# A change to a kernel

A Trainium2 kernel in raw Bass. Each change is traced through the code before it is run; then its result is given, and at the end why.

## The inputs

From the reference program:

~~~python
kernel_name = 'mk_metaformer_d4_conv_nchw256_r4_b13ede'
~~~

The reference program's inputs, by name, type and shape:

~~~text
x: float32 [4, 64, 16, 16]
L0_conv_fc_w: float32 [64, 64]
L0_conv_fc_b: float32 [64]
L0_conv_dist_w: float32 [16, 64]
L0_conv_bn_gamma: float32 [64]
L0_conv_bn_beta: float32 [64]
L0_ffn_router_w: float32 [8, 64]
L0_ffn_w1: float32 [8, 682, 64]
L0_ffn_w2: float32 [8, 64, 682]
L0_ffn_w3: float32 [8, 682, 64]
L1_conv_Wq: float32 [64, 64]
L1_conv_Wk: float32 [16, 64]
L1_conv_Wv: float32 [16, 64]
L1_conv_gamma_q: float32 [64]
L1_conv_beta_q: float32 [64]
L1_conv_gamma_v: float32 [16]
L1_conv_beta_v: float32 [16]
L1_conv_pos_w: float32 [16, 1, 7, 7]
L1_conv_pos_b: float32 [16]
L1_ffn_Wr: float32 [64, 8]
L1_ffn_br: float32 [8]
L1_ffn_W1: float32 [8, 64, 128]
L1_ffn_b1: float32 [8, 128]
L1_ffn_W2: float32 [8, 128, 64]
L1_ffn_b2: float32 [8, 64]
L1_ffn_gamma: float32 [64]
L1_ffn_beta: float32 [64]
L2_conv_w_qkv: float32 [384, 64, 3, 3]
L2_conv_head_scale: float32 [8]
L2_conv_w_out: float32 [64, 128, 1, 1]
L2_conv_gamma: float32 [64]
L2_conv_beta: float32 [64]
L2_ffn_gate_w: float32 [64, 8]
L2_ffn_gate_b: float32 [8]
L2_ffn_w1: float32 [8, 64, 256]
L2_ffn_b1: float32 [8, 256]
L2_ffn_w2: float32 [8, 256, 64]
L2_ffn_b2: float32 [8, 64]
L3_conv_w_l: float32 [32, 64, 3, 3]
L3_conv_s_l: float32 [32]
L3_conv_o_l: float32 [32]
L3_conv_w_r: float32 [32, 64, 3, 3]
L3_conv_s_r: float32 [32]
L3_conv_o_r: float32 [32]
L3_conv_w_t: float32 [32, 64, 3, 3]
L3_conv_s_t: float32 [32]
L3_conv_o_t: float32 [32]
L3_conv_w_b: float32 [32, 64, 3, 3]
L3_conv_s_b: float32 [32]
L3_conv_o_b: float32 [32]
L3_conv_w2: float32 [64, 32, 3, 3]
L3_conv_s2: float32 [64]
L3_conv_o2: float32 [64]
L3_conv_w1: float32 [64, 64, 1, 1]
L3_conv_s1: float32 [64]
L3_conv_o1: float32 [64]
L3_ffn_W_gat: float32 [64, 16]
L3_ffn_att_src: float32 [4, 4]
L3_ffn_att_dst: float32 [4, 4]
L3_ffn_b_gat: float32 [16]
L3_ffn_ln_gamma: float32 [16]
L3_ffn_ln_beta: float32 [16]
L3_ffn_W1: float32 [4, 64, 128]
L3_ffn_b1: float32 [4, 128]
L3_ffn_W2: float32 [4, 128, 64]
L3_ffn_b2: float32 [4, 64]
L3_ffn_edge_index: int32 [2, 262144]
~~~

## The kernel

This version passes the check below. Parts that the changes do not touch are left out, as marked.

~~~python
from contextlib import ExitStack
import numpy as np
import concourse.bass as bass
from concourse import mybir
F32 = mybir.dt.float32
F32R = mybir.dt.float32r
F16 = mybir.dt.float16
I32 = mybir.dt.int32
ALU = mybir.AluOpType
ACT = mybir.ActivationFunctionType
AX = mybir.AxisListType
P = 128
# ... lines 13 to 22 left out
        self.sem, self.n, self.base = sem, 0, 0
# ... lines 24 to 37 left out
        sb = lambda name, shape: ctx.enter_context(nc.sbuf_tensor(name, shape, F32))
# ... lines 39 to 47 left out
        self.PS = ctx.enter_context(nc.psum_tensor("PS", [P, 8, HALF], F32))
    def sem(self, name):
        if name not in self.sems:
            self.sems[name] = self.nc.alloc_semaphore(name)
        return self.sems[name]
# ... lines 53 to 83 left out
def image_copy(eng, m, padded, b, low):
    src = m.PS[0:C, b // 2, (b % 2) * N:(b % 2 + 1) * N].rearrange("c (h w) -> c h w", h=HH)
    dst = padded[low * C:(low + 1) * C, b, 1 - low:1 - low + HH, 1:1 + WW]
    return eng.copy(dst, src) if b < 2 else eng.tensor_copy(dst, src)
def images_scalar(a, m, padded):
# ... lines 89 to 93 left out
    for b in range(2):
        for low in range(2):
            image_copy(a, m, padded, b, low).then_inc(m.sem("norm_first"), 1)
    a.copy(m.XT[0:C, 0:HALF], m.PS[0:C, 0, :]).then_inc(m.sem("norm_xt"), 1)
def images_vector(v, m, padded):
# ... lines 99 to 101 left out
    for b in range(2, B):
        for low in range(2):
            image_copy(v, m, padded, b, low).then_inc(m.sem("norm_second"), 1)
# ... lines 105 to 110 left out
        last = t.transpose(m.PS[0:C, j // 4, (j % 4) * P:(j % 4 + 1) * P], m.Xn[:, j, :], m.ident[:])
# ... lines 112 to 119 left out
        last = t.transpose(m.PS[0:C, j // 4, (j % 4) * P:(j % 4 + 1) * P], m.Xn[:, j, :], m.ident[:])
# ... lines 121 to 217 left out
FAR2 = float(np.nextafter(np.float32(100.0), np.float32(200.0)))
# ... lines 219 to 222 left out
        sb = lambda name, shape: ctx.enter_context(nc.sbuf_tensor("l0c_" + name, shape, F32))
# ... lines 224 to 414 left out
CHUNK = E0 * P
# ... lines 416 to 420 left out
ROUNDER = float(3 << 22)
class L0Weights:
    def __init__(self, nc, ctx, m):
        sb = lambda name, shape, dt=F32: ctx.enter_context(nc.sbuf_tensor("l0w_" + name, shape, dt))
# ... lines 425 to 427 left out
        self.rw, self.iota = sb("rw", [C, E0]), sb("iota", [P, T], F16)
    def sem(self, name):
        return self.m.sem("early_" + name)
    def load(self, sp, w):
# ... lines 432 to 435 left out
        for e in range(E0 // 2):
            for low in range(2):
                for k, name in enumerate(("l0_w1", "l0_w3")):
                    sp.dma_start(self.w13[low * C:(low + 1) * C, e, k, :], w[name][e + low * E0 // 2]).then_inc(S("w13"), 16)
# ... lines 440 to 444 left out
def l0_ffn_stage(nc, m, w, ew):
    with ExitStack() as ctx:
        sb = lambda name, shape, dt=F32: ctx.enter_context(nc.sbuf_tensor("l0f_" + name, shape, dt))
        before, ones, restart = sb("before", [P, P]), sb("ones", [P, P]), sb("restart", [P, E0, NB])
        first, after, begin = sb("first", [P, E0]), sb("after", [P, E0]), sb("begin", [P, CHUNKS])
# ... lines 450 to 458 left out
        tags = sb("tags", [P, NB, 32], F16)
        past, owner, owner32 = sb("past", [P, SPARE, E0 - 1]), sb("owner", [P, CHUNKS * E0]), sb("owner32", [1, SPARE], I32)
        own = sb("own", [P, CHUNKS * E0, E0])
        xh = sb("xh", [P, 2, NB, C], F16)
        dist, hot = sb("dist", [P, 4, CHUNK], F16), sb("hot", [P, 2, NB, CHUNK], F16)
        other = sb("other", [P, NB // 2, CHUNK], F16)
# ... lines 465 to 470 left out
        back = sb("back", [P, 4, T], F32R)
# ... lines 472 to 499 left out
        def _(g):
# ... lines 501 to 517 left out
            for n, (q, i, b) in enumerate(in_order):
# ... lines 519 to 522 left out
                g.tensor_scalar(back[:, n % 4, :], ew.iota[:], token[:, c, k, at:at + 1], None, ALU.is_equal).then_inc(S("back"), 1)
        @block.tensor
        def _(t):
# ... lines 526 to 536 left out
            def dispatch(c):
# ... lines 538 to 542 left out
                for j in range(NB):
                    t.wait_ge(S("hot"), NB * c + j + 1)
                    for x in [hot[:, c % 2, j]] + ([other[:, j // 2]] if two(c, j) else []):
                        for z in range(2):
                            for h in range(2):
                                n = width(c, h)
                                last = t.matmul(m.PS[h * C:(h + 1) * C, 7, 0:n], xh[:, z, j, :], x[:, h * HALF:h * HALF + n],
                                                start=(n_th == 0), stop=(j == NB - 1 and z == 1), skip_group_check=True, tile_position=(0, h * C))
                            n_th += 1
                last.then_inc(S("dispatch"), 1)
            def tag(c):
# ... lines 554 to 558 left out
                for j in range(NB):
                    for x in [hot[:, c % 2, j]] + ([other[:, j // 2]] if two(c, j) else []):
                        for k in range(4):
                            n = min(2 * P, BLOCKS * P - c * CHUNK - k * 2 * P)
                            last = t.matmul(m.PS[32 * k:32 * (k + 1), 7, 0:n], tags[:, j, :], x[:, 2 * P * k:2 * P * k + n],
                                            start=(n_th == 0), stop=(j == NB - 1), skip_group_check=True, tile_position=(0, 32 * k))
# ... lines 565 to 592 left out
            def down(r):
# ... lines 594 to 599 left out
                for k in (2 * u, 2 * u + 1):
                    n = HT[k][1]
                    for i in range(len(blocks(q))):
                        lhsT = ew.w2[0:n, q + i * E0 // 2, k, :] if q < 4 else w2r[0:n, (q - 4) % RINGW, i, k, :]
                        last = t.matmul(m.PS[i * C:(i + 1) * C, 6, q % 2 * P:(q % 2 + 1) * P], lhsT, hid[0:n, q % 2, i, k, :],
                                        start=(k == 0), stop=(k == NJ - 1), skip_group_check=True, tile_position=(0, i * C))
# ... lines 606 to 616 left out
            def combine(q, i):
# ... lines 618 to 622 left out
                for h in range(2):
                    last = t.matmul(m.PS[:, h, :], yhl[:, q % 2, i, :], back[:, n % 4, h * HALF:(h + 1) * HALF],
                                    start=(n == 0), stop=(n == BLOCKS - 1), skip_group_check=True)
# ... lines 626 to 656 left out
        def _(a):
# ... lines 658 to 661 left out
            def distance(i):
                c, j = divmod(i, NB)
                if i >= 4 and not two(*divmod(i - 4, NB)):
                    a.wait_ge(S("hot"), i - 3)
# ... lines 666 to 704 left out
        def _(v):
# ... lines 706 to 735 left out
            do(v.scalar_tensor_tensor(out=skip[:], in0=skip[:], scalar=float(P), in1=after[:], op0=ALU.mult, op1=ALU.add))
# ... lines 737 to 758 left out
            def mark_slots(i):
                c, j = divmod(i, NB)
                n = min(CHUNK, BLOCKS * P - c * CHUNK)
                if two(c, j):
                    go(v.tensor_scalar(other[:, j // 2, :], ew.iota[:], pos[:, 1, j:j + 1], None, ALU.is_equal))
                    v.tensor_scalar(hot[:, 0, j, :], ew.iota[:], pos[:, 0, j:j + 1], None, ALU.is_equal).then_inc(S("hot"), 1)
# ... lines 765 to 768 left out
                v.tensor_scalar(hot[:, c % 2, j, 0:n], dist[:, i % 4, 0:n], half_gap[:, c, j:j + 1], None, ALU.is_equal).then_inc(S("hot"), 1)
# ... lines 770 to 776 left out
            do(v.tensor_tensor(own[:], expert[:].unsqueeze(1).broadcast_to(pairs), over(owner[:], pairs), ALU.is_equal))
# ... lines 778 to 833 left out
def l1_conv_stage(nc, m, w):
    with ExitStack() as ctx:
        sb = lambda name, shape, dt=F32: ctx.enter_context(nc.sbuf_tensor("l1c_" + name, shape, dt))
# ... lines 837 to 873 left out
        def _(g):
# ... lines 875 to 879 left out
            for k, (whole, high, low) in enumerate(((raw7[:], hi7[:], lo7[:]), (raw[:, 0:2, :], hi[:, 0:2, :], lo[:, 0:2, :]))):
# ... lines 881 to 883 left out
                g.tensor_tensor(high, whole, nothing.broadcast_to(whole.shape), ALU.add).then_inc(S("hi"), 1)
                g.wait_ge(S("hi"), k + 1)
                g.tensor_tensor(low, whole, high, ALU.subtract).then_inc(S("split"), 1)
            g.wait_ge(S("high"), 1)
            g.tensor_tensor(lo[:, 2:7, :], raw[:, 2:7, :], hi[:, 2:7, :], ALU.subtract).then_inc(S("split"), 1)
        @block.tensor
        def _(t):
# ... lines 891 to 909 left out
            def picks(g):
                for h in range(HEADS1):
                    for f in range(2):
                        c = 2 * g + f
                        t.wait_ge(S("prod"), c * HEADS1 + h + 1)
                        last = t.matmul(m.PS[f * C:(f + 1) * C, 2, :], pick[:, h, g, :], prod[:, c * HEADS1 + h, :],
                                        start=(g == 0 and h == 0), stop=True, skip_group_check=True)
# ... lines 917 to 938 left out
        def _(a):
            high_scalar(a, m, xs)
            a.wait_ge(S("raw"), 96)
            a.copy(hi[:, 2:7, :], raw[:, 2:7, :]).then_inc(S("high"), 1)
# ... lines 943 to 1044 left out
CAP1 = float(-(-T * 5 // (4 * E1)))
def l1_ffn_stage(nc, m, w, codes):
    with ExitStack() as ctx:
        sb = lambda name, shape, dt=F32: ctx.enter_context(nc.sbuf_tensor("l1f_" + name, shape, dt))
# ... lines 1049 to 1093 left out
        def _(t):
# ... lines 1095 to 1125 left out
            for s in range(2):
                for j, (h, e) in enumerate(steps):
# ... lines 1128 to 1130 left out
                    last = t.matmul(m.PS[h * C:(h + 1) * C, (0, 6)[s], 0:N], w2g[:, 2 * h + s, e, :], hid[:, j, s * N:(s + 1) * N],
                                    start=(e == 0), stop=True, skip_group_check=True)
# ... lines 1133 to 1164 left out
        def _(v):
# ... lines 1166 to 1179 left out
            do(v.tensor_scalar(cap[:], m.PS[0:B, 4, 0:E1], float(T // B), None, ALU.mult))
# ... lines 1181 to 1227 left out
def l2_conv_stage(nc, m, w, codes):
    with ExitStack() as ctx:
        sb = lambda name, shape, dt=F32: ctx.enter_context(nc.sbuf_tensor("l2c_" + name, shape, dt))
# ... lines 1231 to 1441 left out
        def _(v):
# ... lines 1443 to 1457 left out
            for x in range(2):
                high = (row[:, 0:2], row[:, 0:3:2])[x]
                low = (row[:, 2:4], row[:, 1:4:2])[x]
                do(v.tensor_tensor(sign[:, x, 1:2], low[:, 0:1], low[:, 1:2], ALU.add))
                do(v.tensor_tensor(sign[:, x, 0:1], high[:, 0:1], high[:, 1:2], ALU.add))
# ... lines 1463 to 1517 left out
CAP2 = float(-(-T * 5 // (4 * E2)))
FLT_MAX = float(np.finfo(np.float32).max)
def l2_ffn_stage(nc, m, w, codes):
    with ExitStack() as ctx:
        sb = lambda name, shape, dt=F32: ctx.enter_context(nc.sbuf_tensor("l2f_" + name, shape, dt))
# ... lines 1523 to 1529 left out
        pick32, pick = sb("pick32", [E2, E2, C]), sb("pick", [E2, E2, C], F16)
        probT, ohT16 = sb("probT", [E2, T]), sb("ohT16", [E2, T], F16)
        ohT, one, count, ones = sb("ohT", [E2, T]), sb("one", [E2, T]), sb("count", [E2, T]), sb("ones", [E2, C])
# ... lines 1533 to 1545 left out
        digits = [(x, d) for x in range(2) for d in range(FINE)]
# ... lines 1547 to 1574 left out
        def _(t):
# ... lines 1576 to 1591 left out
            def downs(p):
# ... lines 1593 to 1596 left out
                for h in range(2):
                    last = t.matmul(m.PS[rows(h), 6 + e % 2, :], w2[:, e, j, :], hid[:, (2 * p + h) % R, :],
                                    start=(j == 0), stop=(j == 1), skip_group_check=True, tile_position=(0, h * C))
# ... lines 1600 to 1634 left out
            codes.hist_tensor(t, range(EVERY))
# ... lines 1636 to 1656 left out
        def _(v):
            do = lambda ins: m.dve_step(v, ins)
            norm_vector(v, m, 1e-5)
            codes.digits_vector(v)
            v.wait_ge(m.sem("norm_xt"), 2 * m.norms + 2)
            v.wait_ge(S("xs"), 1)
            v.tensor_tensor(xs[C:2 * C, :], m.XT[0:C, :], xs[0:C, :], ALU.subtract).then_inc(S("xs"), 1)
            codes.hot_vector(v, digits[0:12])
            v.wait_ge(S("logits"), 1)
            do(v.tensor_copy(prob[:, :, 0:E2], m.PS[:, 0, 0:NB * E2].rearrange("p (n e) -> p n e", n=NB)))
            softmax_vector(v, m, prob[:, :, 0:E2], P, NB, mx[:], "l2f", 1)
            top_mask_vector(v, m, prob, top8, mark, NB, E2, 1, E2)
            v.tensor_tensor(picked[:], mark[:, :, 0:E2], prob[:, :, 0:E2], ALU.mult).then_inc(S("picked"), 1)
            codes.hot_vector(v, digits[12:32])
            v.wait_ge(S("const"), 6)
            v.wait_ge(S("probT"), 1)
            v.tensor_scalar(ohT16[:], probT[:], 0.0, None, ALU.is_gt).then_inc(S("ohT16"), 1)
            codes.hot_vector(v, digits[32:44])
            def select(e):
                v.wait_ge(S("down"), 2 * e + 2)
                v.wait_ge(S("wide"), e + 1)
                v.copy_predicated(y[:], wide[:, e, :].bitcast(I32), m.PS[:, 6 + e % 2, :]).then_inc(S("y"), 1)
                v.wait_ge(S("y"), e + 1)
            for e in range(E2):
                select(e)
                if e < 2:
                    codes.hot_vector(v, digits[44 + 10 * e:54 + 10 * e])
                if e == 2:
                    do(v.tensor_scalar(ohT[:], probT[:], 0.0, None, ALU.is_gt))
                    do(v.tensor_tensor_scan(count[:], one[:], ohT[:], 0.0, ALU.mult, ALU.add))
                    v.scalar_tensor_tensor(out=count[:], in0=count[:], scalar=CAP2, in1=probT[:], op0=ALU.is_le, op1=ALU.mult).then_inc(S("kept"), 1)
            v.wait_ge(S("scale"), 1)
            do(v.tensor_tensor(y[:], y[:], m.PS[:, 2, :], ALU.add))
            do(v.tensor_tensor(y[:], y[:], m.PS[:, 3, :], ALU.mult))
            for j, (x, op) in enumerate(((None, None), (FLT_MAX, ALU.is_gt), (-FLT_MAX, ALU.is_lt))):
                if op is None:
                    do(v.tensor_tensor(flag[:], y[:], y[:], ALU.not_equal))
                else:
                    do(v.tensor_scalar(flag[:], y[:], x, None, op))
                ins = v.copy_predicated(y[:], flag[:], fill[:, j:j + 1].broadcast_to([P, HALF]))
                do(ins) if j < 2 else ins.then_inc(m.sem("y_ready"), 1)
            codes.folded_vector(v)
            back_vector(v, m, stacked=True)
    m.norms += 1
    m.backs += 1
MID = 32
EDGES = 262144
PER = EDGES // P
SEGS = 8
SEGW = T // SEGS
AGO = 2
SLOT = 6
T_BITS = T.bit_length() - 1
CODES = SEGW * T
NO_EDGE = -float(1 << 24)
OUTSIDE = float(2 * SEGS * CODES)
LAST = 16.5 * OUTSIDE
REST, FEW = 16, 8
ENDS = 32
LATE = 2
SLOTS = (ENDS + LATE) * 8
FINE = 32
SHARE = 4
EVERY = SLOTS // SHARE
HIST_BANK = 5
class Codes:
    def __init__(self, nc, ctx, m):
        sb = lambda name, shape, dt=F32: ctx.enter_context(nc.sbuf_tensor("l3k_" + name, shape, dt))
        self.m = m
        self.code, self.key = sb("code", [P, PER]), sb("key", [P, PER])
        self.rest, self.ends = sb("rest", [P, REST, 8]), sb("ends", [P, ENDS + LATE, 8])
        self.late = sb("late", [P, ENDS, 8])
        self.first = sb("first", [P, SEGS, 8])
        self.num, self.part, self.place = sb("num", [P, SEGS, 8], I32), sb("part", [P, 2, SEGS, 8], I32), sb("place", [P, 2, SEGS, 8])
        self.most, self.over = sb("most", [P, 2]), sb("over", [P, 3])
        self.top, self.rounds = sb("top", [1, 2]), sb("rounds", [1, 2], I32)
        self.diag, self.red, self.hist = sb("diag", [P, FINE, SHARE]), sb("red", [P, FINE]), sb("hist", [P, NB])
        self.ind, self.fold = sb("ind", [P, SHARE]), sb("fold", [P, FINE])
    def packing(self, nc, ctx):
        self.edge = ctx.enter_context(nc.sbuf_tensor("l3k_edge", [P, 2, PER], I32))
    def whole(self, nc, ctx):
        sb = lambda name, shape, dt: ctx.enter_context(nc.sbuf_tensor("l3k_" + name, shape, dt))
        self.slot, self.digit, self.digit16 = sb("slot", [P, SLOTS], I32), sb("digit", [P, 2, SLOTS], I32), sb("digit16", [P, 2, SLOTS], F16)
        self.hot = sb("hot", [P, 2, FINE, SLOTS], F16)
    def narrow(self, nc, ctx):
        self.spread = ctx.enter_context(nc.sbuf_tensor("l3k_spread", [P, SEGS, REST * 8], F32))
    def sem(self, name):
        return self.m.sem("l3k_" + name)
    def load(self, sp, w):
        for j in range(2):
            sp.dma_start(self.edge[:, j, :], w["edges"][j].rearrange("(p n) -> p n", p=P)).then_inc(self.sem("w"), 16)
    def code_vector(self, v):
        S, do, go, edge, code, key = self.sem, lambda ins: self.m.dve_step(v, ins), self.m.dve_step.go_on, self.edge, self.code, self.key
        v.wait_ge(S("w"), 32)
        do(v.tensor_scalar(code[:], edge[:, 1, :], float(T - 1), OUTSIDE, ALU.subtract, ALU.mult))
        do(v.scalar_tensor_tensor(out=code[:], in0=edge[:, 1, :], scalar=1.0, in1=code[:], op0=ALU.add, op1=ALU.max))
        do(v.tensor_scalar(key[:], edge[:, 0, :], float(T - 1), float(T), ALU.min, ALU.mult))
        do(v.tensor_tensor(code[:], code[:], key[:], ALU.add))
        do(v.tensor_scalar(key[:], edge[:, 0, :], float(T - 1), LAST, ALU.is_ge, ALU.mult))
        do(v.tensor_tensor(key[:], code[:], key[:], ALU.subtract))
    def rest_vector(self, v):
        do, go, key = lambda ins: self.m.dve_step(v, ins), self.m.dve_step.go_on, self.key
        kept = self.kept[:]
        do(v.scalar_tensor_tensor(out=kept, in0=key[:], scalar=float(SEGS * CODES), in1=key[:], op0=ALU.is_le, op1=ALU.mult))
        for g in range(REST):
            go(v.max(self.rest[:, g, :], kept[:, g * (PER // REST):(g + 1) * (PER // REST)]))
        do(v.scalar_tensor_tensor(out=key[:], in0=key[:], scalar=float(SEGS * CODES) - LAST, in1=self.code[:], op0=ALU.is_le, op1=ALU.mult))
        do(v.tensor_reduce(self.over[:, 0:1], self.rest[:, :, 7:8], AX.XY, ALU.max))
    def group(self, g):
        return self.key[:, g * (PER // ENDS):(g + 1) * (PER // ENDS)]
    def next_vector(self, v, groups):
        step = self.m.dve_step
        for g in groups:
            step.go_on(v.match_replace(out=self.group(g), in_to_replace=self.ends[:, g, :], in_values=self.group(g), imm_value=NO_EDGE))
        v.wait_ge(step.sem, step.n)
    def ends_vector(self, v, groups, kept):
        step = self.m.dve_step
        for g in groups:
            step.go_on(v.max(kept[:, g, :], self.group(g)))
        v.wait_ge(step.sem, step.n)
    def digits_vector(self, v):
        do, go, flat = lambda ins: self.m.dve_step(v, ins), self.m.dve_step.go_on, self.ends[:].rearrange("p g k -> p (g k)")
        every = ENDS // LATE
        for g in range(LATE):
            go(v.max(self.ends[:, ENDS + g, :], self.late[:, g * every:(g + 1) * every, :].rearrange("p g k -> p (g k)")))
        v.wait_ge(self.m.dve_step.sem, self.m.dve_step.n)
        do(v.tensor_reduce(self.over[:, 1:2], self.ends[:, ENDS:, 7:8], AX.XY, ALU.max))
        do(v.tensor_scalar(self.slot[:], flat, float((T - 1) * T + 1), -1.0, ALU.subtract, ALU.max))
        do(v.tensor_scalar(self.digit[:, 0, :], self.slot[:], FINE.bit_length() - 1, None, ALU.arith_shift_right))
        do(v.tensor_scalar(self.digit[:, 1, :], self.slot[:], FINE - 1, None, ALU.bitwise_and))
        do(v.tensor_copy(self.digit16[:], self.digit[:]))
    def hot_vector(self, v, digits):
        for x, d in digits:
# ... lines 1790 to 1798 stand in the diff
        S, do, go, m = self.sem, lambda ins: self.m.dve_step(v, ins), self.m.dve_step.go_on, self.m
        grid = m.ident[:].rearrange("p (d c) -> p d c", c=SHARE)
        do(v.tensor_reduce(self.ind[:], grid.rearrange("p d c -> p c d"), AX.X, ALU.add))
        do(v.tensor_reduce(self.fold[:], grid, AX.X, ALU.add))
        v.wait_ge(S("hist"), 1)
        do(v.tensor_tensor(self.diag[:], m.PS[:, HIST_BANK, 0:P].rearrange("p (d c) -> p d c", c=SHARE),
                           self.ind[:].unsqueeze(1).broadcast_to([P, FINE, SHARE]), ALU.mult))
        v.tensor_reduce(self.red[:], self.diag[:], AX.X, ALU.add).then_inc(S("red"), 1)
    def first_vector(self, v):
        S, do, go, m = self.sem, lambda ins: self.m.dve_step(v, ins), self.m.dve_step.go_on, self.m
        flat = self.rest[:].rearrange("p g k -> p (g k)")
        for s in range(SEGS):
            go(v.tensor_scalar(self.spread[:, s, :], flat, float(s * CODES), None, ALU.subtract))
        do(v.tensor_scalar(self.key[:], self.code[:], float(SEGS * CODES), 0.0, ALU.is_le, ALU.add, accum_out=self.most[:, 0:1]))
        do(v.scalar_tensor_tensor(out=self.spread[:], in0=self.spread[:], scalar=float(CODES), in1=self.spread[:], op0=ALU.is_le, op1=ALU.mult))
        for s in range(SEGS):
            go(v.max(self.first[:, s, :], self.spread[:, s, :]))
        v.wait_ge(m.dve_step.sem, m.dve_step.n)
        do(v.tensor_reduce(self.over[:, 2:3], self.first[:, :, SLOT:SLOT + 1], AX.XY, ALU.max))
        do(v.tensor_reduce(self.most[:, 1:2], self.over[:], AX.X, ALU.max))
        v.tensor_scalar(self.most[:, 1:2], self.most[:, 1:2], 0.0, None, ALU.is_gt).then_inc(S("most"), 1)
        self.split_vector(v, self.first[:], slice(0, SEGS))
    def split_vector(self, v, values, s):
        do, go = lambda ins: self.m.dve_step(v, ins), self.m.dve_step.go_on
        do(v.tensor_scalar(self.num[:, s], values, 1.0, None, ALU.subtract))
        go(v.tensor_scalar(self.part[:, 0, s], self.num[:, s], T_BITS, None, ALU.arith_shift_right))
        do(v.tensor_scalar(self.part[:, 1, s], self.num[:, s], T - 1, None, ALU.bitwise_and))
        do(v.tensor_copy(self.place[:, :, s], self.part[:, :, s]))
    def most_tensor(self, t):
        S, m = self.sem, self.m
        t.wait_ge(S("red"), 1)
        for j in range(4):
            last = t.matmul(m.PS[32 * j:32 * (j + 1), 6, P:P + NB], self.red[:], self.fold[:, j:FINE:4], start=True, stop=True, tile_position=(0, 32 * j))
        last.then_inc(S("counted"), 1)
        t.wait_ge(S("most"), 1)
        t.transpose(m.PS[0:1, 7, 0:P], self.most[:, 0:1], m.ident[:])
        t.transpose(m.PS[0:1, 7, P:2 * P], self.most[:, 1:2], m.ident[:]).then_inc(S("most_turned"), 1)
    def rounds_vector(self, v):
        S, do, m, top, rounds = self.sem, lambda ins: self.m.dve_step(v, ins), self.m, self.top, self.rounds
        v.wait_ge(S("counted"), 1)
        do(v.tensor_copy(self.hist[:], m.PS[:, 6, P:P + NB]))
        v.wait_ge(S("most_turned"), 1)
        do(v.tensor_reduce(top[:], m.PS[0:1, 7, 0:2 * P].rearrange("o (k p) -> o k p", k=2), AX.X, ALU.max))
        do(v.tensor_tensor(top[:, 0:1], top[:, 0:1], top[:, 1:2], ALU.mult))
        do(v.tensor_scalar(rounds[:, 0:1], top[:, 0:1], 3.0, 4.0, ALU.add, ALU.max))
        do(v.tensor_scalar(rounds[:, 0:1], rounds[:, 0:1], 2, None, ALU.arith_shift_right))
        do(v.tensor_scalar(rounds[:, 1:2], top[:, 1:2], 1.0, None, ALU.add))
def l3_conv(nc, m, w, codes):
    with ExitStack() as ctx:
        sb = lambda name, shape: ctx.enter_context(nc.sbuf_tensor("l3c_" + name, shape, F32))
        w4, w2, w1 = sb("w4", [P, len(PAIRS), P]), sb("w2", [P, 9, C]), sb("w1", [C, C])
        so4, so = sb("so4", [P, 2]), sb("so", [P, 4])
        xp, pp = sb("xp", [P, B, PADH, PADW]), sb("pp", [P, B, PADH, PADW])
        seq, keep, top = sb("seq", [P, T]), sb("keep", [P, T]), sb("top", [P, T])
        x2, y = sb("x2", [P, HALF]), sb("y", [P, HALF])
        codes.narrow(nc, ctx)
        S = lambda name: m.sem("l3c_" + name)
        nw = 7
        block = ctx.enter_context(nc.Block())
        def order(buf, br, b0, nb):
            s = buf[MID * br:MID * (br + 1), b0 * N:(b0 + nb) * N]
            if br < 2:
                s = s.rearrange("p (b h w) -> p b h w", b=nb, h=HH)
                return s[:, :, :, ::-1] if br == 0 else s
            s = s.rearrange("p (b w h) -> p b h w", b=nb, w=WW)
            return s[:, :, ::-1, :] if br == 2 else s
        image = lambda buf, br, b: order(buf, br, b, 1).rearrange("p b h w -> p (b h) w")
        inner = lambda br, b: pp[MID * br:MID * (br + 1), b, 1:1 + HH, 1:1 + WW]
        branch = lambda br, h, b: m.PS[MID * br:MID * (br + 1), 2 + h, b * N:(b + 1) * N].rearrange("p (h w) -> p h w", h=HH)
        turns = [[(br, b) for br in two for b in range(2)] for two in ((0, 1), (2, 3))]
        @block.sync
        def _(sp):
            for dst, src in ((w4, "l3_w4"), (w2, "l3_w2"), (w1, "l3_w1"), (so4, "l3_so4"), (keep, "keep")):
                sp.dma_start(dst[:], w[src]).then_inc(S("w"), 16)
            for odd in range(2):
                sp.dma_start(so[odd * C:(odd + 1) * C, :], w["l3_so"]).then_inc(S("w"), 16)
        @block.gpsimd
        def _(g):
            g.memset(xp[:], 0.0).then_inc(m.sem("padded_zero"), 1)
            g.wait_ge(m.sem("padded_zero"), m.pads + 1)
# ... lines 1879 to 1967 left out
ROUND, MOST_GROUPS = float(1 << 23), 32768.0
LN2, LEAST_EXPONENT = float(np.log(2.0)), 127.0
# ... lines 1970 to 1975 left out
def l3_graph(nc, m, w, codes, countT, out):
    with ExitStack() as ctx:
        sb = lambda name, shape, dt=F32: ctx.enter_context(nc.sbuf_tensor("l3g_" + name, shape, dt))
# ... lines 1979 to 1981 left out
        iota = sb("iota", [P, T], F16)
        top8, place, place16 = sb("top8", [P, 8]), codes.place, sb("place16", [P, SEGS, 8], F16)
        hot_t, hot_s = sb("hot_t", [P, 2, SLOT, SEGW], F16), sb("hot_s", [P, 2, SLOT, T], F16)
        eye = sb("eye", [P, 2 * T - P], F16)
# ... lines 1986 to 2008 left out
        one, zero = sb("one", [P, P]), sb("zero", [1, HALF], F16)
# ... lines 2010 to 2120 left out
        def _(v):
# ... lines 2122 to 2127 left out
            def hot(s, i):
                v.wait_ge(S(f"free{s}"), SLOT * i + SLOT)
                v.tensor_tensor(hot_t[:, s % 2], iota[:, 0:SEGW].unsqueeze(1).broadcast_to([P, SLOT, SEGW]),
                                place16[:, s, 0:SLOT].unsqueeze(2).broadcast_to([P, SLOT, SEGW]), ALU.is_equal).then_inc(S(f"hot{s}"), 1)
                for j in range(SLOT):
                    v.tensor_scalar(hot_s[:, s % 2, j, :], iota[:], place[:, 1, s, j:j + 1], None, ALU.is_equal).then_inc(S(f"hot{s}"), 1)
# ... lines 2134 to 2166 left out
            def draw_few():
# ... lines 2168 to 2171 left out
                for s in range(SEGS):
                    hot(s, 0)
                    if s in between:
                        between[s]()
            def draw_any():
# ... lines 2177 to 2179 left out
                for s in range(SEGS):
                    do(v.scalar_tensor_tensor(out=key, in0=codes.code[:], scalar=float((s + 1) * CODES), in1=codes.code[:], op0=ALU.is_le, op1=ALU.mult))
                    do(v.tensor_scalar(key, key, float(s * CODES), None, ALU.subtract))
                    step = Chain(S(f"draw{s}"))
                    num, part = codes.num, codes.part
                    with v.Fori(0, R) as i:
# ... lines 2186 to 2195 left out
                        hot(s, i)
# ... lines 2197 to 2294 left out
        def _(t):
# ... lines 2296 to 2308 left out
            flags = dict(skip_group_check=True)
            def segment(s):
# ... lines 2311 to 2318 left out
                with t.Fori(0, R) as i:
                    for j in range(SLOT):
                        t.wait_ge(S(f"hot{s}"), (SLOT + 1) * i + (j + 2))
# ... lines 2322 to 2525 left out
def tap_pairs(taps):
    rest = taps.shape[3:]
    out = np.zeros((2, C, len(PAIRS)) + rest, np.float32)
    for j, (dy, dx) in enumerate(PAIRS):
        for low in range(2):
            if dy + low < 3:
                out[low, :, j] = taps[dy + low, dx]
# ... lines 2533 to 2625 left out
~~~

## The check

Each version is built for the chip and then run in the instruction-level simulator with its race detector on. The run must end, and the outputs must be finite and agree with the reference within bounds. A version can fail by a data race, a semaphore race, a deadlock, NaN or inf, wrong values, a read of memory that it has not written, or a refusal by the build. The simulator fills memory that was never written with NaN and refuses most reads of bytes that still belong to an earlier tile.

## Change 1, to the kernel above

~~~diff
--- before.py
+++ after.py
@@ -1790,9 +1790,9 @@
             v.tensor_scalar(self.hot[:, x, d, :], self.digit16[:, x, :], float(d), None, ALU.is_equal).then_inc(self.sem("hot"), 1)
     def hist_tensor(self, t, part):
         t.wait_ge(self.sem("hot"), 2 * FINE)
-        high, low = (self.hot[:, x].rearrange("p d n -> p (d n)") for x in range(2))
+        high, low = self.hot[:, 0], self.hot[:, 1]
         for i in part:
-            last = t.matmul(self.m.PS[:, HIST_BANK, 0:P], high[:, i::EVERY], low[:, i::EVERY], start=(i == 0), stop=(i == EVERY - 1), skip_group_check=True)
+            last = t.matmul(self.m.PS[:, HIST_BANK, 0:P], high[:, :, SHARE * i:SHARE * (i + 1)], low[:, :, SHARE * i:SHARE * (i + 1)], start=(i == 0), stop=(i == EVERY - 1), skip_group_check=True)
         if i == EVERY - 1:
             last.then_inc(self.sem("hist"), 1)
     def folded_vector(self, v):
~~~

### Trace

1. The diff has one hunk, in `hist_tensor`.
- `high, low` change from flattened `[P, FINE * SLOTS]` views of `self.hot[:, x]` to the unflattened `self.hot[:, 0]` and `self.hot[:, 1]`, each `[P, FINE, SLOTS]`.
- The stationary and moving operands change from `high[:, i::EVERY]` and `low[:, i::EVERY]` to `[:, :, SHARE * i:SHARE * (i + 1)]`. The output `PS[:, HIST_BANK, 0:P]`, the flags, the wait on `hot` and the increment of `hist` are untouched.

2. Constants: `SLOTS = (32 + 2) * 8 = 272`, `SHARE = 4`, `EVERY = 68`, `FINE = 32`. The hot buffer is `[P, 2, 32, 272]` in F16. The old flat length is 32 * 272 = 8704, and a step of 68 gives 8704 / 68 = 128 columns. Since 272 = 4 * 68, old column m lies at digit m // 4 and slot i + 68 * (m % 4).

3. New view: digit d in 0..31 and c in 0..3, giving 32 * 4 = 128 columns. Column m = 4d + c lies at digit m // 4 and slot 4i + m % 4.
- i = 0 reads slots 0, 1, 2, 3 of every digit row.
- i = 34 reads slots 136 to 139.
- i = 67 reads slots 268 to 271, and the slice end is 272, exactly the row's end.
The 68 trips cover each of the 272 slots once. Nothing is skipped, repeated or out of bounds.

4. Does the consumer depend on the old slot assignment? `folded_vector` reads the bank as `"p (d c) -> p d c"` with `c=SHARE` and multiplies by `self.ind[:]`. That is the identity summed over d, so it is 1 where p % 4 == c. Only products with equal c in row and column survive. Under both versions equal c within one i means the same slot in `high` and `low`. The surviving terms, summed over i and c, are one indicator product per slot and partition. `fold` groups rows by p // 4, which is still the high digit. The partial sums per c differ from before, but `tensor_reduce(self.red[:], self.diag[:], AX.X, ALU.add)` and the matmul with `self.fold[:, j:FINE:4]` add all four shares.

5. Could a partial sum be rounded differently? The operands are 0 or 1 in F16 and PSUM accumulates in fp32. One cell gains at most 128 per trip, so at most 68 * 128 = 8704, well below 2^24. Every partial is exact, so reassigning slots to shares leaves the final counts bit-identical.

6. Do off-diagonal cells leak? Cells with c != c' hold different pair counts than before. They are finite integers multiplied by `ind` = 0, which gives 0, so nothing enters `red`.

7. Are all bytes written before the read? `hot_vector` writes `self.hot[:, x, d, :]`, the full 272 slots, with one increment per digit. The calls in the second level are `digits[0:12]`, `[12:32]`, `[32:44]`, then `[44:54]` and `[54:64]`, so 12 + 20 + 12 + 10 + 10 = 64. `t.wait_ge(self.sem("hot"), 2 * FINE)` waits for 64, before the first matmul. The new view needs no digit row or slot outside that set, so no race or unwritten read arises.

8. Accumulation: `start=(i == 0)` and `stop=(i == EVERY - 1)` stand on one output of 128 fp32 columns, 512 bytes in bank 5. The call `codes.hist_tensor(t, range(EVERY))` runs i = 0 to 67, so `hist` is incremented once at i = 67. Bits and bank ownership are as before.

9. Is each operand legal? Partitions come from dim 0 with one row's step, and the later dims step 272 elements and 1 element inside the row, as the Trainium skill's SBUF page asks. The start is 4i F16 elements, a multiple of 8 bytes from the slice base, so element alignment holds. The stationary operand has 128 columns and the moving operand 128, within 128 and 512.

10. Does the two-level free pattern meet a refusal? The output is 2-D `[128, 128]` while the operands are `[128, 32, 4]`. Element counts match. The tensor encoding is described as 4-D with step and count pairs, so two free levels fit. Fast weight load would apply to 128 F16 columns. Its column-step limit is -1,023 to 1,024, and 272 and 1 both lie within it. Its chunk of 32 columns is 8 whole digit rows, so the chunk does not cut a group of four. The Trainium skill does not say whether the builder compares operand ranks, so this stays a small residual risk with no printed line that refuses it.

11. Weighing: coverage, pairing, exactness, waits and accumulation all close. The riskiest new access is the stationary `high[:, :, SHARE * i:SHARE * (i + 1)]`. Its column order 4d + c agrees with the `"p (d c) -> p d c"` view in `folded_vector`. The forecast is that the version passes, with a builder shape refusal as the main remaining doubt.

Verdict before the run: it passes the check (chance of passing: 89 in 100).

### Result

The version was refused by the build.

~~~text
AssertionError: matmul: the stationary operand (lhsT) lowers to [[17408, 128], [272, 32], [1, 4]], which must be a [K, M] pattern with exactly one free dimension (got 3 dims including the partition dim); slice or rearrange lhsT so its free dims merge (the compiler back end: "RHS AP can only have one free dimension")
  line 2523, in build: stage(nc, m, w, codes)
  line 1574, in l2_ffn_stage: @block.tensor
  line 1635, in _: codes.hist_tensor(t, range(EVERY))
  line 1795, in hist_tensor: last = t.matmul(self.m.PS[:, HIST_BANK, 0:P], high[:, :, SHARE * i:SHARE * (i + 1)], low[:, :, SHARE * i:SHARE * (i + 1)], start=(i == 0), stop=(i == EVERY - 1), skip_group_check=True)
~~~

## Trying a fix

The build refuses the stationary operand of the `hist_tensor` matmul. `self.hot` is `[P, 2, FINE, SLOTS]`, so a partition holds 2 * 32 * 272 = 17408 elements. The changed matmul line takes `high[:, :, SHARE * i:SHARE * (i + 1)]`: 32 digits at step 272, each with 4 slots at step 1. A run of 4 does not reach the next digit, so `[272, 32]` and `[1, 4]` cannot merge into the one free dimension that the message demands. The old `i::EVERY` had one step of 68. A repair that keeps the new slot assignment and one matmul per `i` must put the four adjacent slots of all digits at one step. Changing only the high slice to the old stride would pair different slots with the low ones. The buffer's layout, its writer and its reader are therefore changed together.

~~~diff
--- before.py
+++ after.py
@@ -1738,5 +1738,5 @@
         sb = lambda name, shape, dt: ctx.enter_context(nc.sbuf_tensor("l3k_" + name, shape, dt))
         self.slot, self.digit, self.digit16 = sb("slot", [P, SLOTS], I32), sb("digit", [P, 2, SLOTS], I32), sb("digit16", [P, 2, SLOTS], F16)
-        self.hot = sb("hot", [P, 2, FINE, SLOTS], F16)
+        self.hot = sb("hot", [P, 2, EVERY, FINE * SHARE], F16)
     def narrow(self, nc, ctx):
         self.spread = ctx.enter_context(nc.sbuf_tensor("l3k_spread", [P, SEGS, REST * 8], F32))
@@ -1788,10 +1788,10 @@
     def hot_vector(self, v, digits):
         for x, d in digits:
-            v.tensor_scalar(self.hot[:, x, d, :], self.digit16[:, x, :], float(d), None, ALU.is_equal).then_inc(self.sem("hot"), 1)
+            v.tensor_scalar(self.hot[:, x, :, SHARE * d:SHARE * (d + 1)], self.digit16[:, x, :].rearrange("p (i c) -> p i c", c=SHARE), float(d), None, ALU.is_equal).then_inc(self.sem("hot"), 1)
     def hist_tensor(self, t, part):
         t.wait_ge(self.sem("hot"), 2 * FINE)
         high, low = self.hot[:, 0], self.hot[:, 1]
         for i in part:
-            last = t.matmul(self.m.PS[:, HIST_BANK, 0:P], high[:, :, SHARE * i:SHARE * (i + 1)], low[:, :, SHARE * i:SHARE * (i + 1)], start=(i == 0), stop=(i == EVERY - 1), skip_group_check=True)
+            last = t.matmul(self.m.PS[:, HIST_BANK, 0:P], high[:, i, :], low[:, i, :], start=(i == 0), stop=(i == EVERY - 1), skip_group_check=True)
         if i == EVERY - 1:
             last.then_inc(self.sem("hist"), 1)
~~~

Each operand is now 128 contiguous F16 columns, column 4d + c holding digit d at slot 4i + c, which is what `folded_vector` expects. The buffer keeps 2 * 68 * 128 = 17408 elements, and 64 writes still raise `hot` to 64. Each write covers 68 groups of 4, disjoint between digits. The remaining risks are a left-out user of the old layout and a race detector that treats interleaved writes coarsely; both look small. Chance of passing: 92 in 100.

The patched version passed the check.

The run confirms that the build accepts the operands and that the outputs agree with the reference within bounds; the patched version was not run on a chip. The patch cures the fault for the check. Each matmul still takes four adjacent slots of every digit, the size is kept and no wait is added. What it gives up is contiguous writes: `hot_vector` now writes runs of 4. Whether the moving slice alone needed the new layout was not tested.

## Why change 1 failed

The deciding rule comes from the message: the stationary operand of a matmul is a `[K, M]` pattern with exactly one free dimension. Two free levels that each count more than one merge only where the outer step equals the inner step times the inner count. Before the change, `high[:, i::EVERY]` on the flattened view was protected by having a single step. The message names only the stationary operand; the moving slice had the same form and is not named.

On a chip. The build refuses this version, so no program exists and nothing reaches a chip.

The trace in hindsight. Step 10 went wrong. It saw operands of `[128, 32, 4]` and concluded "two free levels fit" from the general 4-D encoding of operands, which does not show what matmul's stationary operand accepts. It framed the doubt as a comparison of operand ranks, while the rule counts the free dimensions of `lhsT` alone. Step 9, "Is each operand legal?", checked the partition step, alignment and column counts but not whether the free levels merge.

Step 10's fast-weight-load argument is also unsound. The limit it cites applies to one column step, and 272 and 1 were tested separately, although no single step describes the 128 columns.

Steps 2 to 5 hold by the arithmetic of the printed lines; the patched version keeps the slot assignment of step 3 and passes.

To carry over. When a change re-slices a matmul's stationary operand, write out its lowered `[step, count]` levels and check that the free ones with a count above one merge into one, each outer step being the inner step times the inner count. A matching column count of 128 does not show this.
